# A change to a kernel

A Trainium2 kernel in raw Bass. Each change is traced through the code before it is run; then its result is given, and at the end why.

## The inputs

From the reference program:

~~~python
kernel_name = 'mk_vit_tower_cls_d2_tok_img768_r4_ea8677'
~~~

The reference program's inputs, by name, type and shape:

~~~text
x: float32 [32, 3, 96, 96]
cls_tok: float32 [1, 1, 192]
L0_tok_W: float32 [768, 192]
L0_tok_b: float32 [192]
L0_tok_positions: float32 [1, 192, 14, 14]
L0_tok_cls_embedding: float32 [1, 1, 192]
L0_attn_A_w1: float32 [192, 384]
L0_attn_A_b1: float32 [384]
L0_attn_A_w2: float32 [384, 16]
L0_attn_A_b2: float32 [16]
L0_attn_B_w1: float32 [192, 384]
L0_attn_B_b1: float32 [384]
L0_attn_B_w2: float32 [384, 16]
L0_attn_B_b2: float32 [16]
L0_attn_C_w1: float32 [192, 384]
L0_attn_C_b1: float32 [384]
L0_attn_C_w2: float32 [384, 16]
L0_attn_C_b2: float32 [16]
L0_attn_d_w1: float32 [192, 192]
L0_attn_d_b1: float32 [192]
L0_attn_d_w2: float32 [192, 192]
L0_attn_d_b2: float32 [192]
L0_attn_D_param: float32 [192]
L0_attn_log_dt: float32 [192]
L0_ffn_Wr: float32 [8, 192]
L0_ffn_Wi: float32 [8, 768, 192]
L0_ffn_bi: float32 [8, 768]
L0_ffn_Wo: float32 [8, 192, 768]
L0_ffn_bo: float32 [8, 192]
L1_attn_down_W: float32 [192, 96]
L1_attn_down_b: float32 [96]
L1_attn_up_W: float32 [96, 192]
L1_attn_up_b: float32 [192]
L1_attn_f_in_W: float32 [96, 384]
L1_attn_f_conv_w: float32 [192, 4]
L1_attn_f_conv_b: float32 [192]
L1_attn_f_xproj_W: float32 [192, 56]
L1_attn_f_dt_W: float32 [24, 192]
L1_attn_f_dt_b: float32 [192]
L1_attn_f_A_log: float32 [192, 16]
L1_attn_f_D: float32 [192]
L1_attn_f_out_W: float32 [192, 96]
L1_attn_f_ln_g: float32 [96]
L1_attn_f_ln_b: float32 [96]
L1_attn_b_in_W: float32 [96, 384]
L1_attn_b_conv_w: float32 [192, 4]
L1_attn_b_conv_b: float32 [192]
L1_attn_b_xproj_W: float32 [192, 56]
L1_attn_b_dt_W: float32 [24, 192]
L1_attn_b_dt_b: float32 [192]
L1_attn_b_A_log: float32 [192, 16]
L1_attn_b_D: float32 [192]
L1_attn_b_out_W: float32 [192, 96]
L1_attn_b_ln_g: float32 [96]
L1_attn_b_ln_b: float32 [96]
L1_ffn_router_w: float32 [8, 192]
L1_ffn_router_b: float32 [8]
L1_ffn_expert_w: float32 [8, 192, 192]
L1_ffn_expert_b: float32 [8, 192]
~~~

## The kernel

This version passes the check below. Parts that the changes do not touch are left out, as marked.

~~~python
import numpy as np
import concourse.bass as bass
from concourse import mybir
from contextlib import ExitStack
BATCH, SEQ, D = 32, 38, 192
GROUPS = 4
IMG = BATCH // GROUPS
T = IMG * SEQ
HALF = T // 2
GRID = 6
NP = GRID * GRID
KP, PDIM = 6, 128
DM, DR = 128, 64
# ... lines 14 to 17 left out
QB = 2
MAIN_BLOCKS, FEAT_BLOCKS = DM // FB, D // FB
REST_BLOCKS = FEAT_BLOCKS - MAIN_BLOCKS
QSTEPS = FEAT_BLOCKS // QB
SLOTS, AHEAD, EXPS = 4, 2, 3
WARM = 24
MIX_PARTS, MIX_FROM = 6, QSTEPS - 2
EXPERTS, FFN = 8, 768
FT = FFN // 128
BN, RANK = 96, 24
TILES, TW = 3, 102
STARTS = (0, 101, 202)
# ... lines 30 to 34 left out
PER_HALF = GROUPS // HALVES
HALF_CAP = -(-PER_HALF * TILES * TW // 128)
HALF_BLOCKS = (PER_HALF * TILES * TW * 2 + EXPERTS * 127) // 128
# ... lines 38 to 40 left out
SCAN_BLOCKS = 5
# ... lines 42 to 49 left out
    at, out = 0, {}
# ... lines 51 to 80 left out
    def __init__(self, sem, per_group, start=0):
        self.sem, self.per_group, self.start = sem, per_group, start
    def after(self, g, k):
        return g * self.per_group + (self.start + k)
# ... lines 85 to 88 left out
def vit_tower(nc, x_p, c128a, c64a, c128, c64, ex_m, ex_r, ex_b, out_m, out_r):
    fp32, bf16, i32, u32 = mybir.dt.float32, mybir.dt.bfloat16, mybir.dt.int32, mybir.dt.uint32
    ALU, ACT, AX = mybir.AluOpType, mybir.ActivationFunctionType, mybir.AxisListType
    with ExitStack() as ctx:
# ... lines 93 to 96 left out
        def sig(name, per_group):
            return Signal(sem(name), per_group)
# ... lines 99 to 103 left out
        posb_m = sb("posb_m", [128, NP])
        posb_r = sb("posb_r", [DR, NP])
# ... lines 106 to 108 left out
        WX = sb("WX", [128, 3, FFN + FT * D + FT])
# ... lines 110 to 114 left out
        def cm(name, a=0, b=None, p=128, p0=0):
            buf, (at, width) = (CMA, ATA[name]) if name in ATA else (CM, AT[name])
            return buf[p0:p, at + a:at + (width if b is None else b)]
# ... lines 118 to 120 left out
        def halves(name, of=None):
# ... lines 122 to 124 left out
        P, M, Q = Stage(), Stage(), Stage()
        L = Stage()
        FW, BW = Stage(), Stage()
# ... lines 128 to 146 left out
        P.V, Q.V = VK[:, 0:T], VK[:, T:2 * T]
# ... lines 148 to 158 left out
        M.Cm, M.Cr, M.VE, M.RS, M.SQm, M.SQr, M.SQrK = Q.Cm, Q.Cr, Q.VE, Q.RS, Q.SQm, Q.SQr, Q.SQrK
        gate_buffers(M, "m")
        gate_buffers(Q, "q")
        M.ACCK = sb("m_ACC", [128, TILES * D + DR])
        M.ACC = M.ACCK[:, 0:TILES * D].rearrange("p (t n) -> p t n", t=TILES)
        GX = WX[:, :, :].rearrange("p b n -> p (b n)")[:, 0:(EXPERTS + EXPERTS // 2) * T].rearrange("p (e t) -> p e t", t=T)
        scan_buffers(P, "p")
        scan_buffers(Q, "q")
        xp = sb("xp", [128, KP, IMG * NP])
        HID = sb("HID", [128, 10, T])
# ... lines 169 to 174 left out
        YS = sb("YS", [BN, 2, T])
        Om = sb("Om", [128, T])
        Or = sb("Or", [DR, T])
# ... lines 178 to 190 left out
        dAq, BBq = (x[:, :].rearrange("p (a b t) -> p a b t", a=SLOTS, b=QB) for x in (dAK, BBK))
# ... lines 192 to 200 left out
        GA = xp[0:TW, :, :].rearrange("p k t -> p (k t)")[:, 0:2 * TILES * D].rearrange("p (t k n) -> p t k n", k=2, n=D)
# ... lines 202 to 208 left out
        FW.URrK, FW.GRrK, BW.URrK, BW.GRrK = P.XrK[:, :], HIDrK[:, :], P.Xm[:, :], HID[:, 2, :]
        for s, src, z, ur, gr in ((FW, Q, ZS[:, :], P.Xr, HIDr),
                                  (BW, P, aP[:, 1, 0, :], P.Xm[0:DR, :], HID[0:DR, 2, :])):
            s.DL, s.UP, s.OM, s.WV, s.TM = src.DL, src.UP, src.OM, src.WV, src.TM
            s.Cw = src.V[:, :]
            s.CV = src.WV[:, :]
            s.YT = src.V[0:BN, :]
            s.ZS, s.URr, s.GRr = z, ur, gr
        DIRS = (FW, BW)
        L.Cm, L.Cr, L.VE, L.RS, L.SQm, L.SQr, L.Xm, L.Xr = P.Cm, P.Cr, P.VE, P.RS, P.SQm, P.SQr, M.Xm, M.Xr
# ... lines 219 to 233 stand in the diff
        rows_d = nc.dram_tensor("rows_d", [2, 2, D, T], fp32, kind="Internal").ap()
        h_md = nc.dram_tensor("h_md", [GROUPS, DM, T], fp32, kind="Internal").ap()
# ... lines 236 to 243 left out
        s_wide = [sem(f"s_wide{i}") for i in range(3)]
# ... lines 245 to 265 left out
        M.acc_started, M.back_T = sig("m_acc_started", 1), sig("m_back_T", 1)
        Q.gates_ready, Q.gates_T, Q.gates_T_ready = (sig("q_" + x, 1) for x in ("gates_ready", "gates_T", "gates_T_ready"))
        P.w_ready, Q.w_ready, base_ready = sig("p_w_ready", 1), sig("q_w_ready", 2), sig("base_ready", 1)
# ... lines 269 to 271 left out
        P.rows_written, rows_written = both_passes("rows_written", 96)
        P.landed, landed = zip(*(both_passes(f"landed{i}", 32 * QSTEPS // SLOTS) for i in range(SLOTS)))
        (P.b_times_w, b_times_w), (P.decay_ready, decay_ready) = (both_passes(x, QSTEPS) for x in ("b_times_w", "decay_ready"))
        P.scanned, q_scanned = both_passes("q_scanned", QSTEPS)
        P.product, q_product = both_passes("q_product", QSTEPS)
        P.summed, q_summed = both_passes("q_summed", QSTEPS)
        b_mm, c_mm, c_copied, y_taken = sig("b_mm", 2), sig("c_mm", 2), sig("c_copied", 2), sig("y_taken", 2)
        P.residual, M.residual, Q.residual = sig("p_residual", 1), sig("m_residual", 1), sig("q_residual", 1)
        P.chain, M.chain, Q.chain = sig("p_chain", 1), sig("m_chain", M_CHAIN), sig("q_chain", 19)
        PREP.chain, NORM.chain = sig("prep_chain", 10), sig("norm_chain", 2)
        P.work = P
        hb_copied = sig("hb_copied", 1)
        xtok_mm, xtok_copied = sig("xtok_mm", 2), sig("xtok_copied", 2)
        scan_out = sig("scan_out", 1)
        pair_ready, ranks_mm, slots_ready = sig("pair_ready", 1), sig("ranks_mm", 1), sig("slots_ready", 1)
        table, table_ready = sem("table"), sem("table_ready")
        t_mm, xt_copied, wide_mm, gelu_ready = sig("t_mm", 1), sig("xt_copied", 1), sig("wide_mm", 2), sig("gelu_ready", 2)
        narrow_mm, y_copied = sig("narrow_mm", 1), sig("y_copied", 1)
        rows_ready, rows_chain, mixed = sig("rows_ready", 1), sig("rows_chain", 3), sig("mixed", TILES)
        final = Signal(sem("final"), 1, start=1)
        tok_mm = sig("tok_mm", 2)
        hid_mm, hid_ready = sig("hid_mm", 11), sig("hid_ready", 11)
        a_mm, b1_mm, c1_mm = sig("a_mm", 1), sig("b1_mm", 1), sig("c1_mm", 1)
        a_ready, b1_ready, c1_ready = sig("a_ready", 1), sig("b1_ready", 1), sig("c1_ready", 1)
# ... lines 296 to 302 stand in the diff
        dt24_mm, dt24_ready, dt_mm, dt_raw = sig("dt24_mm", 2), sig("dt24_ready", 2), sig("dt_mm", 2), sig("dt_raw", 2)
        exp_dt, log_dt_ready = sig("exp_dt", 2), sig("log_dt_ready", 2)
        y_gated, out_mm, out_copied = sig("y_gated", 2), sig("out_mm", 2), sig("out_copied", 2)
        bn_mean, bn_centred, bn_squares, bn_var = sig("bn_mean", 2), sig("bn_centred", 2), sig("bn_squares", 2), sig("bn_var", 2)
# ... lines 307 to 318 stand in the diff
                 (slice(0, DR), slice(T, PK), slice(0, HALF), slice(DM, D)),
                 (slice(DR, 128), slice(T, PK), slice(HALF, T), slice(DM, D))]
# ... lines 321 to 352 left out
        def _(sp):
# ... lines 354 to 370 left out
            def fill_slot(k, c, slot, signal):
                for kind, ring in enumerate((dAq, BBq)):
                    rows, per, j = rows_d[k, kind, 0:DM, :], MAIN_BLOCKS, c * QB
                    if j >= MAIN_BLOCKS:
                        rows, per, j = rows_d[k, kind, DM:D, :], REST_BLOCKS, j - MAIN_BLOCKS
                    rows = rows.rearrange("(i j) t -> i j t", j=per)[:, j:j + QB, :].rearrange("i j t -> i (j t)")
# ... lines 377 to 382 left out
            def first(s, p, m):
# ... lines 384 to 651 left out
        def _(act):
# ... lines 653 to 705 left out
            def hidden(g, first, last):
                for i in range(first, last):
# ... lines 708 to 711 left out
                    nc.scalar.activation(dst, PS[0:rows, hidden_bank(g, i), 0:T], ACT.Silu,
                                         bias=cm("m1_b", j, j + 1, p=rows)).then_inc(hid_ready.sem, 1)
# ... lines 714 to 755 left out
            def q_decay(g, k, c):
                slot = c % SLOTS
# ... lines 758 to 795 left out
            def gelus(b):
# ... lines 797 to 801 left out
                for h in range(2):
                    act.wait_ge(wide_mm.sem, wide_mm.after(b, h + 1))
                    for j in range(HALF_FT):
                        f = h * HALF_FT + j
                        tables[0] = None
                        last = nc.scalar.activation(HX[:, p, f, :], PS[:, wide_bank(b, h), j * 128:(j + 1) * 128], ACT.Gelu,
                                                    bias=WX[:, p, FFN + f:FFN + f + 1])
                    last.then_inc(gelu_ready.sem, 1)
            def first(s, p, m):
                for n in range(QSTEPS):
# ... lines 812 to 824 left out
                    if p is not None:
# ... lines 826 to 831 left out
                        if n == (3 if s is None else 4):
# ... lines 833 to 837 left out
                            nc.scalar.activation(P.UP[DR:128, T:PK], P.Xr[:, HALF:T], ACT.Copy).then_inc(packed_x.sem, 1)
# ... lines 839 to 845 left out
                        if n == 6:
# ... lines 847 to 856 stand in the diff
                        nc.scalar.activation(XTOK[0:TW, 0:2, :], PS[0:TW, MEAN_BANK, 0:2 * D].rearrange("p (t n) -> p t n", n=D), ACT.Copy).then_inc(xtok_copied.sem, 1)
                        act.wait_ge(xtok_mm.sem, xtok_mm.after(m, 2))
                        nc.scalar.activation(XTOK[0:TW, 2, :], PS[0:TW, MEAN_BANK, 0:D], ACT.Copy).then_inc(xtok_copied.sem, 1)
# ... lines 860 to 862 left out
            first_pass(act, first)
# ... lines 864 to 935 left out
        def _(dve):
# ... lines 937 to 960 left out
            def gate_views(s):
                L, q, oh1, oh2, L2, w = [s.gate[0:TW, j] for j in range(6)]
# ... lines 963 to 967 left out
            def gates_top(s, g, bank):
                (L, q, oh1, oh2, L2, w), (m1, m2, gap, ratio, den, inv, w2, rk) = gate_views(s)
                rank = cm("rank", p=TW).unsqueeze(1).broadcast_to([TW, TILES, EXPERTS])
                dve.wait_ge(s.logits_T.sem, s.logits_T.after(g, 1))
                link(s, g, nc.vector.tensor_copy(L, PS[0:TW, bank, 0:TILES * EXPERTS].rearrange("p (t e) -> p t e", e=EXPERTS)))
                def pick(src, m, oh):
                    link(s, g, nc.vector.tensor_reduce(m, src, AX.X, ALU.max))
                    link(s, g, nc.vector.tensor_tensor(q, src, over(m), ALU.is_equal))
                    link(s, g, nc.vector.tensor_tensor(q, q, rank, ALU.mult))
                    link(s, g, nc.vector.tensor_reduce(rk, q, AX.X, ALU.max))
                    link(s, g, nc.vector.tensor_tensor(oh, q, over(rk), ALU.is_equal))
                pick(L, m1, oh1)
                link(s, g, nc.vector.scalar_tensor_tensor(L2, oh1, -3.0e38, L, ALU.mult, ALU.add))
                pick(L2, m2, oh2)
                nc.vector.tensor_tensor(gap, m2, m1, ALU.subtract).then_inc(s.gap_ready.sem, 1)
                if s is M:
                    nc.vector.tensor_tensor(w, oh1, oh2, ALU.add).then_inc(pair_ready.sem, 1)
                if s is Q:
                    nc.vector.tensor_tensor(s.gate[0:TW, 6], L, over(m1), ALU.subtract).then_inc(shift_ready.sem, 1)
# ... lines 987 to 1005 left out
            def give_slots(g):
# ... lines 1007 to 1016 left out
                nc.vector.tensor_copy(slot_u[:, :, :], KEEP[:, :, 2 * EXPERTS + 2:2 * EXPERTS + 4]).then_inc(slots_ready.sem, 1)
            def gates_rows(s, g, bank):
                dve.wait_ge(s.gates_T.sem, s.gates_T.after(g, 1))
                nc.vector.tensor_copy(s.LW, PS[0:EXPERTS, bank, 0:T]).then_inc(s.gates_T_ready.sem, 1)
            def flat(ap, back):
                ap = ap.rearrange("p n t -> p (n t)")
                return ap[:, ::-1] if back else ap
            def first_b_product(g, c):
                slot = c % SLOTS
# ... lines 1026 to 1076 stand in the diff
                    last = nc.vector.tensor_tensor(hv[:, :, 2:SEQ],
                                                   PS[0:rows, bank, 0:IMG * NP].rearrange("p (b t) -> p b t", t=NP),
                                                   pos[:, :].unsqueeze(1).broadcast_to([rows, IMG, NP]), ALU.add)
                last.then_inc(P.residual.sem, 1)
                dve.wait_ge(P.residual.sem, P.residual.after(g, 1))
            def first_scan_input(g):
                dve.wait_ge(delta_ready.sem, delta_ready.after(g, 1))
# ... lines 1084 to 1103 left out
            def steps(g, k):
# ... lines 1105 to 1115 left out
                first = slice(SEQ - 1, SEQ) if k == 1 else slice(0, 1)
# ... lines 1117 to 1138 left out
            def first(s, p, m):
# ... lines 1140 to 1255 left out
            def combine(g):
                dve.wait_ge(gathered.sem, gathered.after(g, 16 * 2 * TILES))
                rows = GA if g else GA0
                for t in range(TILES):
                    last = nc.vector.tensor_scalar(M.ACC[0:TW, t, :], rows[:, t, 0, :], KEEP[:, t, 2 * EXPERTS:2 * EXPERTS + 1], None, ALU.mult)
                last.then_inc(M.acc_started.sem, 1)
                dve.wait_ge(M.acc_started.sem, M.acc_started.after(g, 1))
                for t in range(TILES):
                    nc.vector.scalar_tensor_tensor(M.ACC[0:TW, t, :], rows[:, t, 1, :], KEEP[:, t, 2 * EXPERTS + 1:2 * EXPERTS + 2],
                                                   M.ACC[0:TW, t, :], ALU.mult, ALU.add).then_inc(mixed.sem, 1)
# ... lines 1266 to 1273 stand in the diff
                    if g is not None:
# ... lines 1275 to 1280 stand in the diff
                        steps(g, 1)
                    if tail is not None:
# ... lines 1283 to 1286 left out
                        if n == 6:
                            output_norm(tail, 1)
                            dve.wait_ge(bn_done.sem, bn_done.after(tail, 2))
                            nc.vector.tensor_tensor(YS[:, 0, :], YS[:, 0, :], YS[:, 1, :], ALU.add).then_inc(y_sum.sem, 1)
# ... lines 1291 to 1297 stand in the diff
                    if nxt is not None:
                        if n == 2:
# ... lines 1300 to 1302 left out
                        if n == 10:
                            dve.wait_ge(M.back_T.sem, M.back_T.after(nxt, 1))
                            dve.wait_ge(h_loaded.sem, h_loaded.after(nxt, 32))
# ... lines 1306 to 1312 stand in the diff
                    if nxt == 0 and n in IN_PART_A:
                        copies(IN_PART_A[n])
            def part_b(g, tail, nxt):
                for n in range(QSTEPS):
# ... lines 1317 to 1324 left out
                    if nxt is not None and n == 2:
                        scale(L, nxt, 0)
                    if tail is not None:
                        if n == 2:
# ... lines 1329 to 1335 stand in the diff
                        if n == 6:
                            gates_rows(Q, tail, Q_BANK)
# ... lines 1338 to 1348 left out
        def _(pe):
# ... lines 1350 to 1352 left out
            def mm(out, lhsT, rhs, first, last):
                return nc.tensor.matmul(out, lhsT, rhs, start=first, stop=last)
# ... lines 1355 to 1357 left out
            def mean(s, src, g, li, bank):
                mm(PS[:, bank, 0:T], ones_d[:, :], src.Hm[:, :], True, False)
                mm(PS[:, bank, 0:T], ones_d[:, :], src.HrK[:, :], False, True).then_inc(s.ln_mean.sem, 1)
            def variance(s, g, li, bank):
                pe.wait_ge(s.ln_squares.sem, s.ln_squares.after(g, 2 * li + 2))
                mm(PS[:, bank, 0:T], ones_d[:, :], s.SQm, True, False)
                mm(PS[:, bank, 0:T], ones_d[:, :], s.SQrK[:, :], False, True).then_inc(s.ln_var.sem, 1)
# ... lines 1365 to 1372 stand in the diff
                    k = 3 * which + j
                    last = mm(PS[:, bank, 0:T], cm("m2_w", k * NBLK, (k + 1) * NBLK), HID[:, k, :], j == 0, j == 2)
                return last
            def logits(s, g, bank, wm, wr):
                pe.wait_ge(s.ln_x.sem, s.ln_x.after(g, s.ln_x.per_group))
                both(PS[:, bank, 0:T], s, wm, wr).then_inc(s.logits_mm.sem, 1)
            def logits_T(s, g, bank):
                pe.wait_ge(s.logits_ready.sem, s.logits_ready.after(g, 1))
                for t, a in enumerate(STARTS):
                    last = mm(PS[0:TW, bank, t * EXPERTS:(t + 1) * EXPERTS], s.LWK[:, a:a + TW],
                              cm("ident", 0, EXPERTS), True, True)
                last.then_inc(s.logits_T.sem, 1)
            def gates_T(s, g, bank):
                pe.wait_ge(s.gates_ready.sem, s.gates_ready.after(g, 1))
                for t, a in enumerate(STARTS):
                    at = (5 * TILES + t) * EXPERTS
                    last = nc.tensor.transpose(PS[:, bank, a:a + TW], s.gateK[0:TW, at:at + 128], cm("ident", 0, TW, p=TW))
                last.then_inc(s.gates_T.sem, 1)
            def back(s, g, bank_m, bank_r):
                for t, a in enumerate(STARTS):
                    nc.tensor.transpose(PS[:, bank_m, a:a + TW], s.ACC[0:TW, t, 0:DM], cm("ident", 0, TW, p=TW))
                    at = t * D + DM
                    last = nc.tensor.transpose(PS[:, bank_r, a:a + TW], s.ACCK[0:TW, at:at + 128], cm("ident", 0, TW, p=TW))
                last.then_inc(s.back_T.sem, 1)
# ... lines 1397 to 1402 left out
            def project_taps(k):
# ... lines 1404 to 1409 left out
                for s in range(4):
                    w, x = tap(s)
                    mm(seqs(out[:, T:PK]), w[:, 192:320], x[:, 0:IMG // 2, :], s == 0, False)
                    last = mm(seqs(out[:, T:PK]), w[:, 128:256], x[:, IMG // 2:, :], False, s == 3)
                return last
            def packed(out, name, x, p=128):
                main, lower, upper = (w[0:p, :] for w in halves(name))
                mm(out[:, 0:T], main, x[:, 0:T], True, True)
                mm(out[:, T:PK], lower, x[:, 0:HALF], True, False)
                return mm(out[:, T:PK], upper, x[:, HALF:T], False, True)
# ... lines 1420 to 1437 stand in the diff
                pe.wait_ge(y_gated.sem, y_gated.after(g, k + 1))
                if k or not is_first(g):
                    pe.wait_ge(bn_log.sem, bn_log.after(g, k))
                contract(PS[0:BN, AFTER_BANK[k], 0:T], "fb"[k] + "out", DIRS[k].CV[:, 0:T], DIRS[k].GRrK, BN).then_inc(out_mm.sem, 1)
            def direction_mean(g, k):
                pe.wait_ge(out_copied.sem, out_copied.after(g, k + 1))
                mm(PS[0:BN, AFTER_BANK[k], 0:T], ones_bn[:, :], DIRS[k].YT, True, True).then_inc(bn_mean.sem, 1)
            def direction_var(g, k):
                pe.wait_ge(bn_squares.sem, bn_squares.after(g, k + 1))
                mm(PS[0:BN, AFTER_BANK[k], 0:T], ones_bn[:, :], Q.SQm[0:BN, :], True, True).then_inc(bn_var.sem, 1)
            def add_states(bank, c, products):
                for i in range(QB):
                    j, x = c * QB + i, products[:, i, :]
                    if j < MAIN_BLOCKS:
                        at = MAIN_BLOCKS - 1 - j
                        last = mm(PS[:, bank, 0:T], cm("gsum", at, at + 128), x, j == 0, j == MAIN_BLOCKS - 1)
                    else:
                        at = FEAT_BLOCKS - 1 - j
# ... lines 1456 to 1469 left out
            def token_rows(g, tiles):
                for t in tiles:
                    a, col = STARTS[t], t % 2 * D
# ... lines 1473 to 1475 left out
            def ranks(g):
                pe.wait_ge(pair_ready.sem, pair_ready.after(g, 1))
                tri = cm("tri", p=TW)
                for t in range(TILES + 1):
                    out = PS[0:TW, ROUTE_BANK, t * EXPERTS:(t + 1) * EXPERTS]
                    for u in range(min(t + 1, TILES)):
                        last = mm(out, tri if u == t else ones_tw[:, :], M.gate[0:TW, 5, u, :], u == 0, u == min(t, TILES - 1))
                last.then_inc(ranks_mm.sem, 1)
# ... lines 1484 to 1496 stand in the diff
                mean(P, P, p, 0, MEAN_BANK)
            def to_delta(p):
                pe.wait_ge(hid_ready.sem, hid_ready.after(p, 2))
                (mw, ml, mu), (rw, rl, ru) = halves("d_w2"), halves("d_w2", cr)
                out = PS[:, MEAN_BANK, :]
# ... lines 1502 to 1507 left out
            def turn(b):
# ... lines 1509 to 1512 left out
                elif b:
                    pe.wait_ge(xt_copied.sem, xt_copied.after(b - 1, 1))
                nc.tensor.transpose(PS[:, SHARED_BANK, 0:128], XB[:, p, 0:DM], cm("ident"))
                nc.tensor.transpose(PS[:, SHARED_BANK, 128:256], XB[:, p, DR:D], cm("ident")).then_inc(t_mm.sem, 1)
# ... lines 1517 to 1544 stand in the diff
                        mm(out, WX[:, p, f * 128:(f + 1) * 128], XT[:, p, 0, :], True, False)
                        last = mm(out, WXR[:, p, f * 128:(f + 1) * 128], XT[:, p, 1, :], False, True)
                    last.then_inc(wide_mm.sem, 1)
            def narrow(b):
                p = b % 3
                pe.wait_ge(gelu_ready.sem, gelu_ready.after(b, 2))
                pe.wait_ge(s_narrow[p], 32 * (b // 3) + 32)
                if b + 2 < BLOCKS:
                    pe.wait_ge(xt_copied.sem, xt_copied.after(b + 2, 1))
                else:
                    pe.wait_ge(y_copied.sem, y_copied.after(b - 1, 1))
                out = PS[:, SHARED_BANK, 256:256 + D]
                for f in range(FT):
                    w = FFN + FT + f * D
                    last = mm(out, HX[:, p, f, :], WX[:, p, w:w + D], f == 0, f == FT - 1)
                last.then_inc(narrow_mm.sem, 1)
# ... lines 1561 to 1568 stand in the diff
                if p == 0:
                    patches(0, 0)
                    patches(0, 1)
# ... lines 1572 to 1574 left out
                for n in range(QSTEPS):
# ... lines 1576 to 1583 left out
                    if p is not None:
# ... lines 1585 to 1595 left out
                        if n == 6:
                            pe.wait_ge(hid_ready.sem, hid_ready.after(p, 11))
                            states(p, 0, Y_BANK[p % 2]).then_inc(a_mm.sem, 1)
                    if m is not None:
# ... lines 1600 to 1603 left out
                        if n == 7:
                            logits_T(M, m, ROUTE_BANK)
                            if p is not None:
                                pe.wait_ge(delta_ready.sem, delta_ready.after(p, 1))
# ... lines 1608 to 1610 left out
                        if n == 8:
# ... lines 1612 to 1631 stand in the diff
                    if b is not None:
# ... lines 1633 to 1650 stand in the diff
                        if g is not None:
                            pe.wait_ge(dt_raw.sem, dt_raw.after(g, 1))
# ... lines 1653 to 1655 left out
                        if g is not None:
                            pe.wait_ge(c_copied.sem, c_copied.after(g, 1))
                            project_taps(1).then_inc(in_mm.sem, 1)
                    if tail is not None:
# ... lines 1660 to 1662 left out
                            direction_mean(tail, 1)
# ... lines 1664 to 1673 stand in the diff
                        if n == 11:
                            variance(Q, tail, 0, Q_BANK)
# ... lines 1676 to 1680 left out
                    if nxt is not None:
# ... lines 1682 to 1692 stand in the diff
                    if g is not None and n:
# ... lines 1694 to 1699 stand in the diff
                for n in range(QSTEPS):
# ... lines 1701 to 1709 left out
                    if nxt is not None:
                        if n == 1:
                            variance(L, nxt, 0, L_BANK)
                        if n == 3:
                            pe.wait_ge(L.ln_x.sem, L.ln_x.after(nxt, 1))
                            both(PS[0:BN, L_BANK, 0:T], L, cm("down"), cr("down")).then_inc(bott_mm.sem, 1)
                        if n == 4:
                            pe.wait_ge(bott_ready.sem, bott_ready.after(nxt, 1))
                            project_z(0).then_inc(in_mm.sem, 1)
                            if g is not None:
                                pe.wait_ge(c_copied.sem, c_copied.after(g, 2))
# ... lines 1721 to 1725 left out
                    if tail is not None:
# ... lines 1727 to 1733 stand in the diff
                        sum_step(g, 1, n - 1)
# ... lines 1735 to 1756 left out
def _arrays(inp):
    I = {k: np.asarray(v) for k, v in inp.items()}
# ... lines 1759 to 1764 left out
        buf, (at, width) = (c128a, ATA[name]) if name in ATA else (c128, AT[name])
# ... lines 1766 to 1770 left out
        buf, (at, width) = (c64a, ATRA[name]) if name in ATRA else (c64, ATR[name])
# ... lines 1772 to 1778 left out
    pos = I["L0_tok_positions"][0][:, near][:, :, near].reshape(D, NP)
# ... lines 1780 to 1782 left out
    cls = np.stack([I["cls_tok"][0, 0], I["L0_tok_cls_embedding"][0, 0]], axis=1)
# ... lines 1784 to 1806 left out
    first = np.arange(EXPERTS, dtype=np.float32) * HALF_CAP * 128
# ... lines 1808 to 1835 left out
        for h, tail in enumerate(("", "_r")):
# ... lines 1837 to 1849 left out
    ew = I["L1_ffn_expert_w"].transpose(2, 0, 1)
# ... lines 1851 to 1866 left out
~~~

## The check

Each version is built for the chip and then run in the instruction-level simulator with its race detector on. The run must end, and the outputs must be finite and agree with the reference within bounds. A version can fail by a data race, a semaphore race, a deadlock, NaN or inf, wrong values, a read of memory that it has not written, or a refusal by the build. The simulator fills memory that was never written with NaN and refuses most reads of bytes that still belong to an earlier tile.

## Change 1, to the kernel above

~~~diff
--- before.py
+++ after.py
@@ -219,15 +219,21 @@
         L.Hm, L.Hr, L.HrK, L.XrK, L.SQrK = P.Hm, P.Hr, P.HrK, M.XrK, P.SQrK
         HBm, HBr = HID[:, 0, :], HID[0:DR, 1, :]
         PS = ctx.enter_context(nc.psum_tensor("PS", [128, 8, 512], fp32))
-        Y_BANK = (3, 0)
-        MEAN_BANK, ROUTE_BANK = 4, 7
-        B1_BANK, C1_BANK = 1, 2
+        Y_BANK = (7, 0)
+        MEAN_BANK, ROUTE_BANK = 4, 6
+        B1_BANK, C1_BANK = 2, 1
         HIDDEN_ORDER = (9, 10, 0, 1, 2, 3, 4, 5, 6, 7, 8)
-        HIDDEN_BANKS = (5, 6)
+        HIDDEN_BANK = 5
+        PATCH_BANKS = (HIDDEN_BANK, MEAN_BANK)
         def hidden_bank(g, i):
-            return (HIDDEN_BANKS + (Y_BANK[g % 2],))[i % 3]
-        X_BANK, Z_BANK, L_BANK, Q_BANK, QR_BANK = 6, 5, 5, 7, 4
-        AFTER_BANK, BW_BANK = Y_BANK, (1, 2)
+            return (HIDDEN_BANK, Y_BANK[g % 2])[i % 2]
+        X_BANK, Z_BANK, L_BANK, Q_BANK = 1, 5, 5, 6
+        AFTER_BANK = Y_BANK
+        PSF = PS[:, :, :].rearrange("p b n -> p (b n)")
+        BANK = 512
+        BW = (PS[:, 2, 0:T], PS[:, 4, BANK - T:BANK])
+        BP = (PSF[:, 4 * BANK - QB * T:4 * BANK], PSF[:, 3 * BANK:3 * BANK + QB * T])
+        BPq = [x.rearrange("p (b t) -> p b t", b=QB) for x in BP]
         slots_d = nc.dram_tensor("slots_d", [PLACES * 128, D], fp32, kind="Internal").ap()
         outs_d = [nc.dram_tensor(f"outs_d{h}", [HALF_BLOCKS * 128, D], fp32, kind="Internal").ap() for h in range(HALVES)]
         gates_d = nc.dram_tensor("gates_d", [EXPERTS, T], fp32, kind="Internal").ap()
@@ -296,7 +302,8 @@
         delta_mm, delta_ready, packed_x = sig("delta_mm", 1), sig("delta_ready", 1), sig("packed_x", 1)
         ap_ready, c_times_a = sig("ap_ready", QSTEPS), sig("c_times_a", QSTEPS)
         gates_out, gates_in = sig("gates_out", 16), sig("gates_in", 48)
-        x_doubled, x_gated, mix_mm = sig("x_doubled", 1), sig("x_gated", MIX_PARTS), sig("mix_mm", 1)
+        x_doubled, x_gated, mix_mm, mix_rest_mm = sig("x_doubled", 1), sig("x_gated", MIX_PARTS), sig("mix_mm", 1), sig("mix_rest_mm", 1)
+        main_mixed = sig("main_mixed", 1)
         shift_ready, shift_exp = sig("shift_ready", 1), sig("shift_exp", 1)
         bott_mm, bott_ready = sig("bott_mm", 1), sig("bott_ready", 1)
         in_mm, u_ready, taps_ready = sig("in_mm", 4), sig("u_ready", 2), sem("taps_ready")
@@ -307,12 +314,12 @@
         bn_log, bn_rstd, bn_done = sig("bn_log", 2), sig("bn_rstd", 2), sig("bn_done", 2)
         y_sum, up_proj = sig("y_sum", 1), sig("up_proj", 1)
         block = ctx.enter_context(nc.Block())
-        SHARED_BANK = 3
+        SHARED_BANK = 7
         HALF_FT = FT // 2
         def wide_bank(b, h):
             if b >= HALF_BLOCKS:
-                return (0, 2, 7)[(2 * (b - HALF_BLOCKS) + h) % 3]
-            return ((5, 6), (1, 2))[0 if b < SCAN_BLOCKS else b % 2][h]
+                return (0, 4, 3)[(2 * (b - HALF_BLOCKS) + h) % 3]
+            return ((5, 5) if b < SCAN_BLOCKS else ((5, 3), (1, 2))[b % 2])[h]
         def seqs(ap):
             return ap.rearrange("p (s t) -> p s t", t=SEQ)
         PARTS = [(slice(0, 128), slice(0, T), slice(0, T), slice(0, DM)),
@@ -847,10 +854,10 @@
                             act.wait_ge(a_mm.sem, a_mm.after(p, 1))
                             nc.scalar.activation(AS[p % 2][:, :], PS[:, Y_BANK[p % 2], 0:T], ACT.Abs, bias=cm("m2_b", 0, 1)).then_inc(a_ready.sem, 1)
                     if n == 11 and p is not None:
+                        act.wait_ge(c1_mm.sem, c1_mm.after(p, 1))
+                        nc.scalar.activation(PS[:, C1_BANK, 0:T], PS[:, C1_BANK, 0:T], ACT.Identity, bias=cm("m2_b", 2, 3)).then_inc(c1_ready.sem, 1)
                         act.wait_ge(b1_mm.sem, b1_mm.after(p, 1))
                         nc.scalar.activation(PS[:, B1_BANK, 0:T], PS[:, B1_BANK, 0:T], ACT.Identity, bias=cm("m2_b", 1, 2)).then_inc(b1_ready.sem, 1)
-                        act.wait_ge(c1_mm.sem, c1_mm.after(p, 1))
-                        nc.scalar.activation(PS[:, C1_BANK, 0:T], PS[:, C1_BANK, 0:T], ACT.Identity, bias=cm("m2_b", 2, 3)).then_inc(c1_ready.sem, 1)
                     if n == 8 and m is not None:
                         act.wait_ge(xtok_mm.sem, xtok_mm.after(m, 1))
                         act.wait_ge(scatter_free.sem, scatter_free.after(m, 1))
@@ -1026,51 +1033,51 @@
                 if c == 0:
                     dve.wait_ge(b1_ready.sem, b1_ready.after(g, 1))
                 dve.wait_ge(P.landed[slot].sem, P.landed[slot].after(g, 32 * landings(0, c)))
-                nc.vector.tensor_tensor(BBq[:, slot], BBq[:, slot], PS[:, B1_BANK, 0:T].unsqueeze(1).broadcast_to([128, QB, T]),
+                if c or g:
+                    dve.wait_ge(P.scanned.sem, P.scanned.after(g, c))
+                nc.vector.tensor_tensor(BPq[0], BBq[:, slot], PS[:, B1_BANK, 0:T].unsqueeze(1).broadcast_to([128, QB, T]),
                                         ALU.mult).then_inc(P.b_times_w.sem, 1)
             def first_step(g, c):
                 slot = c % SLOTS
-                if c == 0:
-                    first_b_product(g, 0)
-                if c + 1 < QSTEPS:
-                    first_b_product(g, c + 1)
-                if c == 0:
+                if c:
+                    first_b_product(g, c)
+                else:
                     dve.wait_ge(c1_ready.sem, c1_ready.after(g, 1))
                 dve.wait_ge(P.decay_ready.sem, P.decay_ready.after(g, c + 1))
                 if g or c >= 3:
                     dve.wait_ge(P.summed.sem, P.summed.after(g, c - 2))
                 nc.vector.tensor_tensor(PR3[c % 3], EXq[:, c % EXPS], PS[:, C1_BANK, 0:T].unsqueeze(1).broadcast_to([128, QB, T]),
                                         ALU.mult).then_inc(c_times_a.sem, 1)
+                if c == 0:
+                    first_b_product(g, 0)
                 dve.wait_ge(P.b_times_w.sem, P.b_times_w.after(g, c + 1))
                 dve.wait_ge(ap_ready.sem, ap_ready.after(g, c + 1))
                 if g or c >= 2:
                     dve.wait_ge(P.product.sem, P.product.after(g, c - 1))
                 nc.vector.tensor_tensor_scan(flat(STq[:, c % 2], False), flat(dAq[:, slot], False),
-                                             flat(BBq[:, slot], False), 0.0, ALU.mult, ALU.add).then_inc(P.scanned.sem, 1)
+                                             BP[0], 0.0, ALU.mult, ALU.add).then_inc(P.scanned.sem, 1)
             def b_product(g, k, c):
                 slot = c % SLOTS
                 if c == 0:
                     dve.wait_ge(b_mm.sem, b_mm.after(g, k + 1))
                 dve.wait_ge(landed[slot].sem, landed[slot].after(g, 32 * landings(k, c)))
-                nc.vector.tensor_tensor(BBq[:, slot], BBq[:, slot], PS[:, BW_BANK[k], 0:T].unsqueeze(1).broadcast_to([128, QB, T]),
+                dve.wait_ge(q_scanned.sem, q_scanned.after(g, k * QSTEPS + c))
+                nc.vector.tensor_tensor(BPq[k], BBq[:, slot], BW[k].unsqueeze(1).broadcast_to([128, QB, T]),
                                         ALU.mult).then_inc(b_times_w.sem, 1)
             def direction_step(g, k, c):
                 n, slot, back = k * QSTEPS + c, c % SLOTS, k == 1
-                if c == 0:
-                    b_product(g, k, 0)
-                if c + 1 < QSTEPS:
-                    b_product(g, k, c + 1)
+                b_product(g, k, c)
                 dve.wait_ge(b_times_w.sem, b_times_w.after(g, n + 1))
                 dve.wait_ge(decay_ready.sem, decay_ready.after(g, n + 1))
                 if n >= 2 or not is_first(g):
                     dve.wait_ge(q_product.sem, q_product.after(g, n - 1))
                 nc.vector.tensor_tensor_scan(flat(STq[:, c % 2], back), flat(dAq[:, slot], back),
-                                             flat(BBq[:, slot], back), 0.0, ALU.mult, ALU.add).then_inc(q_scanned.sem, 1)
+                                             BP[k][:, ::-1] if back else BP[k], 0.0, ALU.mult, ALU.add).then_inc(q_scanned.sem, 1)
             def tokens(g):
                 if g:
                     dve.wait_ge(base_ready.sem, base_ready.after(g - 1, 1))
                 for k in range(2):
-                    Hs, rows, pos, cls, bank = ((P.Hm, 128, posb_m, "cls_m", HIDDEN_BANKS[0]), (P.Hr, DR, posb_r, "cls_r", HIDDEN_BANKS[1]))[k]
+                    Hs, rows, pos, cls, bank = ((P.Hm, 128, posb_m, "cls_m", PATCH_BANKS[0]), (P.Hr, DR, posb_r, "cls_r", PATCH_BANKS[1]))[k]
                     hv = seqs(Hs[:, :])
                     nc.vector.tensor_copy(hv[:, :, 0:2], cm(cls, p=rows).unsqueeze(1).broadcast_to([rows, IMG, 2]))
                     dve.wait_ge(tok_mm.sem, tok_mm.after(g, k + 1))
@@ -1266,8 +1273,11 @@
             def add_mixture(g):
                 dve.wait_ge(mix_mm.sem, mix_mm.after(g, 1))
                 dve.wait_ge(out_free.sem, out_free.after(g, 1))
-                nc.vector.tensor_tensor(Om[:, :], Q.Hm[:, :], PS[:, Q_BANK, 0:T], ALU.add)
-                nc.vector.tensor_tensor(Or[:, :], Q.Hr[:, :], PS[0:DR, QR_BANK, 0:T], ALU.add).then_inc(final.sem, 1)
+                nc.vector.tensor_tensor(Om[:, :], Q.Hm[:, :], PS[:, Q_BANK, 0:T], ALU.add).then_inc(main_mixed.sem, 1)
+            def add_mixture_rest(g):
+                dve.wait_ge(mix_rest_mm.sem, mix_rest_mm.after(g, 1))
+                dve.wait_ge(main_mixed.sem, main_mixed.after(g, 1))
+                nc.vector.tensor_tensor(Or[:, :], Q.Hr[:, :], PS[0:DR, X_BANK, 0:T], ALU.add).then_inc(final.sem, 1)
                 dve.wait_ge(final.sem, final.after(g, 1))
             def part_a(g, tail, nxt, mix):
                 for n in range(QSTEPS):
@@ -1275,6 +1285,8 @@
                         direction_step(g, 0, n)
                     if mix is not None and n == 5:
                         add_mixture(mix)
+                    if mix is not None and n == 7:
+                        add_mixture_rest(mix)
                     if g is not None and n == 6:
                         if tail is not None:
                             dve.wait_ge(out_mm.sem, out_mm.after(tail, 2))
@@ -1291,7 +1303,7 @@
                         if n == 7:
                             dve.wait_ge(up_proj.sem, up_proj.after(tail, 1))
                             nc.vector.scalar_tensor_tensor(Q.Hm[:, :], PS[:, Q_BANK, 0:T], cm("up_b", 0, 1), HBm, ALU.add, ALU.add)
-                            nc.vector.scalar_tensor_tensor(Q.Hr[:, :], PS[0:DR, QR_BANK, 0:T], cm("up_b", 1, 2, p=DR), HBr, ALU.add, ALU.add).then_inc(Q.residual.sem, 1)
+                            nc.vector.scalar_tensor_tensor(Q.Hr[:, :], PS[0:DR, Z_BANK, 0:T], cm("up_b", 1, 2, p=DR), HBr, ALU.add, ALU.add).then_inc(Q.residual.sem, 1)
                             dve.wait_ge(Q.residual.sem, Q.residual.after(tail, 1))
                         if n == 9:
                             centre(Q, Q, tail, 0, Q_BANK)
@@ -1306,7 +1318,7 @@
                             if g is not None:
                                 dve.wait_ge(hb_copied.sem, hb_copied.after(g, 1))
                             nc.vector.tensor_tensor(L.Hm[:, :], M.Hm[:, :], PS[:, L_BANK, 0:T], ALU.add)
-                            nc.vector.tensor_tensor(L.Hr[:, :], M.Hr[:, :], PS[0:DR, QR_BANK, 0:T], ALU.add).then_inc(M.residual.sem, 1)
+                            nc.vector.tensor_tensor(L.Hr[:, :], M.Hr[:, :], PS[0:DR, X_BANK, 0:T], ALU.add).then_inc(M.residual.sem, 1)
                             dve.wait_ge(M.residual.sem, M.residual.after(nxt, 1))
                         if n == 11:
                             centre(L, L, nxt, 0, L_BANK)
@@ -1329,7 +1341,7 @@
                             scale(Q, tail, 0)
                         if n == 4:
                             links[Q] = 0
-                            gates_top(Q, tail, QR_BANK)
+                            gates_top(Q, tail, Q_BANK)
                         if n == 5:
                             gates_weights(Q, tail)
                             assert links[Q] == Q.chain.per_group, ("Q", links[Q])
@@ -1365,8 +1377,8 @@
             def hidden(g, first, last):
                 for i in range(first, last):
                     a = HIDDEN_ORDER[i] * 128
-                    if i >= 3:
-                        pe.wait_ge(hid_ready.sem, hid_ready.after(g, i - 2))
+                    if i >= 2:
+                        pe.wait_ge(hid_ready.sem, hid_ready.after(g, i - 1))
                     both(PS[:, hidden_bank(g, i), 0:T], P, cm("m1_w", a, a + 128), cr("m1_w", a, a + 128)).then_inc(hid_mm.sem, 1)
             def states(g, which, bank):
                 for j in range(3):
@@ -1420,18 +1432,18 @@
             def contract(out, name, main, rest, n):
                 mm(out, cm(name, 0, n), main, True, False)
                 return mm(out, cm(name + "_r", 0, n), rest, False, True)
-            def by_state(name, s, bank):
-                mm(PS[:, bank, 0:T], cm(name), s.UP[:, 0:T], True, False)
-                return mm(PS[:, bank, 0:T], cm(name + "_r"), s.URrK, False, True)
+            def by_state(name, s, out):
+                mm(out, cm(name), s.UP[:, 0:T], True, False)
+                return mm(out, cm(name + "_r"), s.URrK, False, True)
             def project_states(g, k):
                 d, s = "fb"[k], DIRS[k]
                 pe.wait_ge(u_ready.sem, u_ready.after(g, k + 1))
                 contract(PS[:, Z_BANK, 0:T], d + "xdt", s.UP[:, 0:T], s.URrK, 128).then_inc(dt24_mm.sem, 1)
                 if not is_first(g):
-                    pe.wait_ge(b_times_w.sem, b_times_w.after(g - 1, (k + 1) * QSTEPS))
-                by_state(d + "xb", s, BW_BANK[k]).then_inc(b_mm.sem, 1)
+                    pe.wait_ge(q_scanned.sem, q_scanned.after(g - 1, (k + 1) * QSTEPS))
+                by_state(d + "xb", s, BW[k]).then_inc(b_mm.sem, 1)
             def project_steps(g, k):
-                by_state("fb"[k] + "xc", DIRS[k], X_BANK).then_inc(c_mm.sem, 1)
+                by_state("fb"[k] + "xc", DIRS[k], PS[:, X_BANK, 0:T]).then_inc(c_mm.sem, 1)
                 pe.wait_ge(dt24_ready.sem, dt24_ready.after(g, k + 1))
                 packed(PS[:, Z_BANK, :], "fb"[k] + "dtw", DT24K).then_inc(dt_mm.sem, 1)
             def direction_out(g, k):
@@ -1484,13 +1496,16 @@
             def patch_products(g, k):
                 lo = (0, DM)[k]
                 for j in range(KP):
-                    last = mm(PS[:, HIDDEN_BANKS[k], 0:IMG * NP], cm("tok_W", j * D + lo, j * D + lo + 128), xp[:, j, :], j == 0, j == KP - 1)
+                    last = mm(PS[:, PATCH_BANKS[k], 0:IMG * NP], cm("tok_W", j * D + lo, j * D + lo + 128), xp[:, j, :], j == 0, j == KP - 1)
                 last.then_inc(tok_mm.sem, 1)
-            def patches(p, k):
+            def patches(p, k, m=None):
                 pe.wait_ge(s_tok, 16)
                 pe.wait_ge(s_x, 16 * p + 16)
                 if p:
                     pe.wait_ge(hid_ready.sem, hid_ready.after(p - 1, 11))
+                    pe.wait_ge(delta_ready.sem, delta_ready.after(p - 1, 1))
+                if k and m is not None:
+                    pe.wait_ge(xtok_copied.sem, xtok_copied.after(m, 2))
                 patch_products(p, k)
             def token_mean(p):
                 pe.wait_ge(P.residual.sem, P.residual.after(p, 1))
@@ -1517,28 +1532,33 @@
             def bank_free(b, h):
                 q = 2 * (b - HALF_BLOCKS) + h
                 if b < SCAN_BLOCKS:
-                    if b:
-                        pe.wait_ge(gelu_ready.sem, gelu_ready.after(b - 1, h + 1))
+                    if h:
+                        pe.wait_ge(gelu_ready.sem, gelu_ready.after(b, 1))
+                    elif b:
+                        pe.wait_ge(gelu_ready.sem, gelu_ready.after(b - 1, 2))
                 elif b == SCAN_BLOCKS:
                     if h == 0:
-                        pe.wait_ge(P.b_times_w.sem, P.b_times_w.after(GROUPS, 0))
+                        pe.wait_ge(c_times_a.sem, c_times_a.after(GROUPS, 0))
                     else:
-                        pe.wait_ge(c_times_a.sem, c_times_a.after(GROUPS, 0))
+                        pe.wait_ge(P.scanned.sem, P.scanned.after(GROUPS, 0))
+                elif b == SCAN_BLOCKS + 1:
+                    pe.wait_ge(gelu_ready.sem, gelu_ready.after(b - 2, 2))
                 elif b < HALF_BLOCKS:
                     pe.wait_ge(gelu_ready.sem, gelu_ready.after(b - 2, h + 1))
                 elif q == 0:
                     pe.wait_ge(scan_out.sem, scan_out.after(GROUPS, 0))
                 elif q == 1:
-                    pe.wait_ge(gelu_ready.sem, gelu_ready.after(HALF_BLOCKS - 2, 2))
+                    pe.wait_ge(xtok_copied.sem, xtok_copied.after(GROUPS, 0))
                 elif q == 2:
-                    pe.wait_ge(slots_ready.sem, slots_ready.after(GROUPS, 0))
+                    pe.wait_ge(gelu_ready.sem, gelu_ready.after(HALF_BLOCKS - 1, 2))
                 else:
                     pe.wait_ge(gelu_ready.sem, gelu_ready.after(HALF_BLOCKS + (q - 3) // 2, (q - 3) % 2 + 1))
-            def widen(b):
+            def widen(b, halves):
                 p = b % 3
-                pe.wait_ge(xt_copied.sem, xt_copied.after(b, 1))
-                pe.wait_ge(s_wide[p], 32 * (b // 3) + 32)
-                for h in range(2):
+                if 0 in halves:
+                    pe.wait_ge(xt_copied.sem, xt_copied.after(b, 1))
+                    pe.wait_ge(s_wide[p], 32 * (b // 3) + 32)
+                for h in halves:
                     bank_free(b, h)
                     for j in range(HALF_FT):
                         out, f = PS[:, wide_bank(b, h), j * 128:(j + 1) * 128], h * HALF_FT + j
@@ -1561,8 +1581,14 @@
             def experts(b):
                 if b + 1 < BLOCKS:
                     turn(b + 1)
+                if 0 <= b < SCAN_BLOCKS:
+                    widen(b, (0,))
+                    if b >= 1:
+                        narrow(b - 1)
+                    widen(b, (1,))
+                    return
                 if 0 <= b < BLOCKS:
-                    widen(b)
+                    widen(b, (0, 1))
                 if b >= 1:
                     narrow(b - 1)
             def first(s, p, m):
@@ -1612,20 +1638,19 @@
                             pe.wait_ge(xtok_copied.sem, xtok_copied.after(m, 1))
                             token_rows(m, (2,))
                     if n in (8, 9) and follows(p) is not None:
-                        patches(p + 1, n - 8)
+                        patches(p + 1, n - 8, m)
                     if n == 11 and p is not None:
-                        if s is not None:
-                            pe.wait_ge(P.b_times_w.sem, P.b_times_w.after(s, QSTEPS))
-                        states(p, 1, B1_BANK).then_inc(b1_mm.sem, 1)
                         if follows(p) is not None:
-                            if m is not None:
-                                pe.wait_ge(xtok_copied.sem, xtok_copied.after(m, 2))
                             token_mean(p + 1)
                         if s is not None:
                             pe.wait_ge(c_times_a.sem, c_times_a.after(s, QSTEPS))
                         states(p, 2, C1_BANK).then_inc(c1_mm.sem, 1)
                     if s is not None and n:
                         first_sum(s, n - 1)
+                    if n == 11 and p is not None:
+                        if s is not None:
+                            pe.wait_ge(P.scanned.sem, P.scanned.after(s, QSTEPS))
+                        states(p, 1, B1_BANK).then_inc(b1_mm.sem, 1)
                     if n == 3 and m is not None:
                         variance(M, m, 0, ROUTE_BANK)
                     b = block_now(s, p, n)
@@ -1633,18 +1658,25 @@
                         experts(b)
             first_pass(pe, first)
             def mixture(g, part):
-                def into(name, col, x, first, last):
-                    mm(PS[:, Q_BANK, 0:T], cm(name, col, col + 128), x, first, last)
-                    return mm(PS[:, QR_BANK, 0:T], cm(name, col + 128, col + 256), x, first, last)
                 if part == 0:
                     pe.wait_ge(Q.gates_T_ready.sem, Q.gates_T_ready.after(g, 1))
-                    into("eb", 0, Q.LWK[:, :], True, False)
+                    mm(PS[:, Q_BANK, 0:T], cm("eb", 0, 128), Q.LWK[:, :], True, False)
                 pe.wait_ge(x_gated.sem, x_gated.after(g, part + 1))
                 for i in (2 * part, 2 * part + 1):
-                    name, at = ("ew", i) if i < EXPERTS else ("ewp", i - EXPERTS)
-                    last = into(name, at * D, GX[:, i, :], False, part == MIX_PARTS - 1 and i % 2 == 1)
+                    name, at = ("ew", i * D) if i < EXPERTS else ("ewp", (i - EXPERTS) * D)
+                    last = mm(PS[:, Q_BANK, 0:T], cm(name, at, at + 128), GX[:, i, :], False, part == MIX_PARTS - 1 and i % 2 == 1)
                 if part == MIX_PARTS - 1:
                     last.then_inc(mix_mm.sem, 1)
+            def mixture_rest(g, part):
+                if part == 0:
+                    if g:
+                        pe.wait_ge(final.sem, final.after(g - 1, 1))
+                    mm(PS[:, X_BANK, 0:T], cm("eb", 128, 256), Q.LWK[:, :], True, False)
+                for i in range(part * MIX_PARTS, (part + 1) * MIX_PARTS):
+                    name, at = ("ew", i * D) if i < EXPERTS else ("ewp", (i - EXPERTS) * D)
+                    last = mm(PS[:, X_BANK, 0:T], cm(name, at + 128, at + 256), GX[:, i, :], False, i == 2 * MIX_PARTS - 1)
+                if part == 1:
+                    last.then_inc(mix_rest_mm.sem, 1)
             def part_a(g, tail, nxt, mix):
                 for n in range(QSTEPS):
                     if n == 0:
@@ -1664,10 +1696,13 @@
                         if n == 5:
                             direction_var(tail, 1)
                         if n == 7:
-                            pe.wait_ge(final.sem, final.after(tail, 0))
+                            if mix is not None:
+                                pe.wait_ge(main_mixed.sem, main_mixed.after(mix, 1))
                             pe.wait_ge(y_sum.sem, y_sum.after(tail, 1))
                             mm(PS[:, Q_BANK, 0:T], cm("up", 0, DM, p=BN), YS[:, 0, :], True, True)
-                            mm(PS[:, QR_BANK, 0:T], cm("up", DM, DM + 128, p=BN), YS[:, 0, :], True, True).then_inc(up_proj.sem, 1)
+                            if g is not None:
+                                pe.wait_ge(dt_raw.sem, dt_raw.after(g, 2))
+                            mm(PS[:, Z_BANK, 0:T], cm("up", DM, DM + 128, p=BN), YS[:, 0, :], True, True).then_inc(up_proj.sem, 1)
                         if n == 8:
                             pe.wait_ge(Q.residual.sem, Q.residual.after(tail, 1))
                             mean(Q, Q, tail, 0, Q_BANK)
@@ -1682,11 +1717,14 @@
                         if n == 9:
                             if g is not None:
                                 pe.wait_ge(dt_raw.sem, dt_raw.after(g, 2))
+                                pe.wait_ge(c_copied.sem, c_copied.after(g, 2))
+                            if mix is not None:
+                                pe.wait_ge(final.sem, final.after(mix, 1))
                             pe.wait_ge(mixed.sem, mixed.after(nxt, TILES))
                             if nxt == 0:
                                 pe.wait_ge(gelu_ready.sem, gelu_ready.after(HALF_BLOCKS, 0))
                                 pe.wait_ge(xtok_copied.sem, xtok_copied.after(GROUPS, 0))
-                            back(M, nxt, L_BANK, QR_BANK)
+                            back(M, nxt, L_BANK, X_BANK)
                         if n == 11:
                             pe.wait_ge(M.residual.sem, M.residual.after(nxt, 1))
                             mean(L, L, nxt, 0, L_BANK)
@@ -1694,6 +1732,10 @@
                         sum_step(g, 0, n - 1)
                     if mix is not None and n + QSTEPS - MIX_FROM - 1 < MIX_PARTS:
                         mixture(mix, n + QSTEPS - MIX_FROM - 1)
+                    if mix is not None and n in (5, 6):
+                        if g is not None:
+                            pe.wait_ge(c_copied.sem, c_copied.after(g, 2))
+                        mixture_rest(mix, n - 5)
                     if nxt == 0 and n in IN_PART_A:
                         experts(IN_PART_A[n])
             def part_b(g, tail, nxt):
@@ -1727,7 +1769,7 @@
                         if n == 3:
                             logits(Q, tail, Q_BANK, cm("er_w", 0, 128), cr("er_w", 0, 128))
                         if n == 4:
-                            logits_T(Q, tail, QR_BANK)
+                            logits_T(Q, tail, Q_BANK)
                         if n == 6:
                             gates_T(Q, tail, Q_BANK)
                     if g is not None and n:
~~~

### Trace

1. Hunks in order.
- Constants: Y_BANK 3→7, ROUTE and Q 7→6, B1/C1 swapped to 2/1, hidden banks 5 and Y instead of 5, 6 and Y, X_BANK 6→1. QR_BANK and BW_BANK are removed. BW, BP and BPq are new PSUM views.
- Signals: mix_rest_mm and main_mixed are new.
- SHARED_BANK 3→7; wide_bank is remapped.
- ACT at n == 11: c1 before b1.
- DVE: b products go to PSUM with no look-ahead, scans read PSUM, and tokens uses PATCH_BANKS.
- DVE: add_mixture is split; the residual reads move to Z_BANK and X_BANK; gates_top reads Q_BANK.
- PE: hidden waits, by_state, project_states waits, patches, bank_free, widen/experts, order at n == 11, mixture_rest, up_proj, back, logits_T.

2. Geometry. T = 8·38 = 304 and QB·T = 608. BP[0] is flat 1440:2048, which is bank 2 columns 416..511 and all of bank 3. BP[1] is flat 1536:2144, which is bank 3 and bank 4 columns 0..95. BW[0] is bank 2, 0:304; BW[1] is bank 4, 208:512. Nothing overlaps, and each BW matmul stays in one bank.

3. Are the operands legal? The product reads BBq (SBUF) and one PSUM tensor and writes fp32 PSUM. The scan reads dAq (SBUF) and BP (PSUM). The Trainium skill's PSUM page allows one PSUM tensor input on VectorE and wants 4-byte writes; both hold. Its Advanced Engine Details page permits one instruction to read several banks. For a write across two banks it states no limit. Both scan operands have 608 elements. The reverse view BP[k][:, ::-1] matches flat(..., True).

4. Is the single BP buffer overwritten early? For c = 0, g = 0 the first pass has no wait and needs none. For c = 1 it waits P.scanned.after(g, 1), and for c = 11, after(g, 11). The scan then waits b_times_w.after(g, c + 1). In the second pass q_scanned.after(g, k*QSTEPS + c) covers the change from BP[0] to BP[1], which share bank 3. Each awaited increment belongs to an earlier DVE instruction, so there is no self-wait cycle.

5. Does PE or ACT touch banks 2 to 4 during scans? First pass: `states(p, 1, B1_BANK)` writes bank 2 after P.scanned.after(s, QSTEPS). ACT's bias on bank 2 waits b1_mm, and the next product at c == 0 waits b1_ready. C1 in bank 1 waits c_times_a.after(s, QSTEPS) and c1_ready. MEAN_BANK 4 is not in BP[0].
Second pass: BW[0] for g waits q_scanned.after(g-1, 12). DVE may then be in k = 1, on banks 3 and 4, while PE writes bank 2. BW[1] waits for after(g-1, 24); DVE is then in k = 0, on banks 2 and 3, while PE writes bank 4. Both pairs are in different banks.

6. Can the new order at n == 11 deadlock? c1 needs c_times_a(s, 12), which needs decay_ready 12 and summed 9. PE issues first_sum(s, 10) next, then b1 waits for scan 12. That scan needs P.product 10, c = 9's product, and not a later PE sum. ACT takes c1 first, as PE does. The producer of ap_ready is unseen; no printed line makes it wait on b1.

7. Hidden banks: i = 2 waits hid_ready 1, i = 10 waits 9. Each waits for i − 2, the previous user of the same bank. i = 1 enters Y_BANK[g % 2], where i = 2 was first before. The line ordering it after group g − 2's scan_out is left out. Before states(p, 0, Y_BANK) PE waits hid_ready 11.

8. Patches use banks 5 and 4. At n = 8, bank 5 waits hid_ready.after(p-1, 11) and delta_ready. At n = 9, bank 4 waits xtok_copied.after(m, 2), which follows token_rows (2,) at n = 8. token_mean waits P.residual(p+1), after DVE has read both patch banks. The removed xtok wait is therefore covered.

9. Expert banks.
- b = 0..4: both halves use bank 5. h = 1 waits gelu(b, 1), and the next h = 0 waits gelu(b-1, 2).
- b = 5: banks 1, 2 after all c_times_a and all scans.
- b = 6: banks 5, 3 after gelu(4, 2); bank 3 is also behind block 5's scan wait in PE order.
- b = 7: waits on block 5's gelus, halves matching.
- HALF_BLOCKS is (1224 + 1016)//128 = 17 with two halves. Block 16 uses 5, 3. Block 17 uses 0 (scan_out) and 4 (xtok_copied). Block 18 h = 0 uses 3 after gelu(16, 2). q = 3 uses bank 0 after gelu(17, 1).

For b = 1..4, narrow(b-1) now sits between the halves of b. It needs gelu(b-1, 2), already possible, and xt_copied(b+1), from turn(b+1) issued first. DVE carries the copies, so ACT waiting for h = 1 does not hold them.

10. Could group 0's bank 3 and 4 work meet late gelus? narrow of the last block waits gelu_ready(b, 2) on PE before project_states(0, 1), and DVE waits for narrow_mm of the last block before its first product of group 0. MATMULs complete in program order by the Trainium skill's TensorE page, so the b_mm of k = 1, whose matmuls write bank 4, comes after. back(M, 0) writes banks 5 and 1 after gelu(17, 0), past every block below 17 that used them.

11. Mixture. Main parts 1..5 run at part_a n = 0..4. DVE reads Q_BANK at n = 5 and increments main_mixed. The rest runs at n = 5 (i = 0..5) and n = 6 (i = 6..11), in X_BANK after c_copied.after(g, 2). All x_gated parts were waited for by part 5. DVE reads at n = 7 after mix_rest_mm and then increments final, having waited main_mixed, so the output store sees Om and Or. Q.Hr is overwritten later in n = 7, after the final wait. GX's next fill follows the next tail's residual, behind mix_rest_mm on DVE.

12. X_BANK: back at n = 9 waits c_copied(g, 2) and final(mix). L's residual reads it at n = 10, and PE waits M.residual at n = 11 before part_b. Z_BANK: up_proj at n = 7 waits dt_raw(g, 2), DVE reads it, and PE waits Q.residual at n = 8 before back writes bank 5 at n = 9. Q_BANK at n = 7 waits main_mixed(mix).

13. Does the earlier wait hang? PE now waits c_copied(g, 2) at n = 5 and dt_raw(g, 2) at n = 7, where 9 was the old place of the dt_raw wait. The project_steps(g, 1) call is in left-out lines, and a call later than n = 5 would deadlock. DVE runs steps(g, 1) at its n == 6, which suggests the projections are issued by then. This does not prove n ≤ 5.

14. Gates: logits_T writes Q_BANK after logits_ready, by which time the logits have been read. gates_top copies it. gates_T waits gates_ready before writing that bank again.

15. Weighing: no fault follows from the printed lines. The remaining doubts are the unseen position of project_steps(g, 1) against the n = 5 wait and hidden i = 1 in the Y bank. The riskiest new access is the bank-crossing BP buffer beside BW in banks 2 and 4. It is closed by `pe.wait_ge(q_scanned.sem, q_scanned.after(g - 1, (k + 1) * QSTEPS))` and by the q_scanned wait in b_product. The expectation is a pass, with a hang as the main alternative.

Verdict before the run: it passes the check (chance of passing: 75 in 100).

### Result

The version passed the check. It also gave the right result on a Trainium2 chip.

## Why change 1 passed

A near version failed with a data race:

~~~text
RaceCondition: Single-core race (core 0)
WRITE(PS) without proper synchronization with prior op READ(PS) which is DVE instruction #46, but this WRITE is only synchronized with DVE instructions through #45.
Prior Instruction I-4673 : DVE TensorScalarPtr wait:S[ap_ready]>=1 out=[dt.float32@ST_set:[[1216, 128], [1, 608]]] in=[dt.float32@dA_set:[[2432, 128], [1, 608]], 0, dt.float32@PS_set+1440:[[4096, 128], [1, 608]]] op0=AluOpType.mult reverse0=False op1=AluOpType.add reverse1=False apply_transpose=False is_tensor_scalar_addr=False is_scalar_tensor_tensor=True is_tensor_tensor_scan=True negate_second_output=False  update:S[q_scanned]++1
[cut]
~~~

From that version to this one:

~~~diff
--- before.py
+++ after.py
@@ -1034,4 +1034,6 @@
                     dve.wait_ge(b1_ready.sem, b1_ready.after(g, 1))
                 dve.wait_ge(P.landed[slot].sem, P.landed[slot].after(g, 32 * landings(0, c)))
+                if c or g:
+                    dve.wait_ge(P.scanned.sem, P.scanned.after(g, c))
                 nc.vector.tensor_tensor(BPq[0], BBq[:, slot], PS[:, B1_BANK, 0:T].unsqueeze(1).broadcast_to([128, QB, T]),
                                         ALU.mult).then_inc(P.b_times_w.sem, 1)
@@ -1060,4 +1062,5 @@
                     dve.wait_ge(b_mm.sem, b_mm.after(g, k + 1))
                 dve.wait_ge(landed[slot].sem, landed[slot].after(g, 32 * landings(k, c)))
+                dve.wait_ge(q_scanned.sem, q_scanned.after(g, k * QSTEPS + c))
                 nc.vector.tensor_tensor(BPq[k], BBq[:, slot], BW[k].unsqueeze(1).broadcast_to([128, QB, T]),
                                         ALU.mult).then_inc(b_times_w.sem, 1)
~~~

The easiest place to break is the single PSUM product buffer `BP[0]`. It replaced the in-place product in `BBq[:, slot]`, which had several slots. The scan of step c reads `BP[0]`, and the next DVE instruction group writes it again with the product of step c + 1. Being on one engine does not order that pair.

The near version lacked the wait. Its message names the prior read: a scan waiting `S[ap_ready]>=1`, reading `PS_set+1440` over 608 elements and incrementing `q_scanned`. 4·512 − 2·304 = 1440, so this is `BP[0]`, and the wait value makes it the scan of g = 0, c = 0. The message does not print the writer. It is likely `first_b_product(g, 1)`, synchronized with DVE only through #45 while the read is #46.

In the passing version `dve.wait_ge(P.scanned.sem, P.scanned.after(g, c))` makes the product wait for that scan. `dve.wait_ge(q_scanned.sem, q_scanned.after(g, k * QSTEPS + c))` does the same in the second pass and at the change to `BP[1]`, which shares bank 3. A failure of that second place alone was not run.

The rule behind the message: a later DVE write needs a wait or an explicit drain covering the earlier DVE read of the same bytes. The Trainium skill measures only same-engine read-after-write, so whether this write-after-read harms a chip is open.

The trace in hindsight. The forecast was right. Step 4 decided it: it followed the one product buffer through c = 0, 1 and 11 and closed on the `P.scanned` and `q_scanned` waits, the very lines the near version lacks. Step 2 holds a false statement: it says that nothing overlaps, but `BP[0]` (1440:2048) and `BP[1]` (1536:2144) share all 512 columns of bank 3; only the `BW` views lie apart from both. Step 4 names the shared bank and closes it with the `q_scanned` wait, so the forecast is unharmed.

Steps 6, 7, 11, 13 and 14 leaned on left-out lines: the `ap_ready` producer, the wait ordering hidden i = 1 in the Y bank, the fill of GX, the place of `project_steps(g, 1)`, and the copy behind `logits_ready`. The pass settles the hang doubt of step 13 and, for the simulated schedule, the Y-bank doubt of step 7. It also shows that the build accepts a product written across banks 2 and 3, for which step 3 found no stated limit; the chip gave the right result with it.

To carry over. When a change routes a per-step product through one buffer instead of rotating slots, check that a wait or an explicit drain orders each new write after the previous reader, even when writer and reader are both DVE instructions.
